# Strassen-Winograd tail of the FFN: bank layout, bias additions and operand copies redistributed across engines

A Trainium2 kernel in raw Bass, reviewed for correctness before it was run.

## The reference

~~~python
import numpy as np
import jax
import jax.numpy as jnp
def _softmax(x, axis=-1):
    return jax.nn.softmax(x, axis=axis)
def _gelu(x):
    return jax.nn.gelu(x, approximate=True)
def _silu(x):
    return jax.nn.silu(x)
def _sigmoid(x):
    return jax.nn.sigmoid(x)
def _layernorm(x, axis=-1, eps=1e-05):
    m = jnp.mean(x, axis=axis, keepdims=True)
    v = jnp.var(x, axis=axis, keepdims=True)
    return (x - m) / jnp.sqrt(v + eps)
def _scatter_add(tgt, idx, src, axis=0):
    return tgt.at[idx].add(src)
def _segment_sum(src, seg, n):
    return jax.ops.segment_sum(src, seg, n)
kernel_name = 'mk_flamingo_gated_d1_seqx_r2_5f55a1'
def setup_inputs(seed: int=0):
    np.random.seed(seed)
    _w = jnp.asarray
    def _rec_inputs():
        import jax
        import jax.numpy as jnp
        _rk = jax.random.key(seed)
        x = -0.000125 + 0.9999 * jax.random.normal(jax.random.fold_in(_rk, 1), (8, 512, 512), jnp.float32)
        _lenS = 512 - jax.random.randint(jax.random.fold_in(_rk, 7), (8,), 0, max(1, 512 // 4) + 1, jnp.int32)
        _lenS2 = 512 - jax.random.randint(jax.random.fold_in(_rk, 8), (8,), 0, max(1, 512 // 4) + 1, jnp.int32)
        _ctx_1024P = jax.random.normal(jax.random.fold_in(_rk, 11), (8, 16, 512), jnp.float32)
        _ctx_1024c = jax.random.dirichlet(jax.random.fold_in(_rk, 511), 0.3 * jnp.ones((16,), jnp.float32), (8, 512))
        _ctx_1024t = jnp.einsum('bsk,bkd->bsd', _ctx_1024c, _ctx_1024P)
        _ctx_1024t = _ctx_1024t * jax.lax.rsqrt(jnp.mean(jnp.square(_ctx_1024t)) + 1e-12) * 0.953939
        ctx_1024 = -1.52775e-05 + 0.999936 * (_ctx_1024t + 0.3 * jax.random.normal(jax.random.fold_in(_rk, 611), (8, 512, 512), jnp.float32))
        _g = jax.random.normal(jax.random.fold_in(_rk, 9001), (2, 1), jnp.float32)
        _g = jnp.sign(_g) * jnp.maximum(jnp.abs(_g), 1.0) + (_g == 0) * 1.0
        g_xattn = _g[0]
        g_ffn = _g[1]
        return (x, ctx_1024, g_xattn, g_ffn)
    x, ctx_1024, g_xattn, g_ffn = _rec_inputs()
    def _L0_xattn_setup():
        import jax, jax.numpy as jnp
        import numpy as np
        N_HEADS = 4
        IN_FEATURES = 512
        def _channel_attention(qm, km, vm, scale):
            b, n, c = qm.shape
            d = c // N_HEADS
            qh = qm.reshape(b, n, N_HEADS, d).transpose(0, 2, 3, 1)
            kh = km.reshape(b, n, N_HEADS, d).transpose(0, 2, 3, 1)
            vh = vm.reshape(b, n, N_HEADS, d).transpose(0, 2, 3, 1)
            scores = jnp.einsum('bhdn,bhen->bhde', qh, kh) * scale
            attn = jax.nn.softmax(scores, axis=-1)
            out = jnp.einsum('bhde,bhen->bhdn', attn, vh)
            return out.transpose(0, 3, 1, 2).reshape(b, n, c)
        key = jax.random.key(seed)
        ks = jax.random.split(key, 20)
        B, HW, C = (2, 8192, 512)
        inp = {'q': jax.random.normal(ks[0], (B, HW, C), dtype=jnp.float32), 'k': jax.random.normal(ks[1], (B, HW, C), dtype=jnp.float32), 'v': jax.random.normal(ks[2], (B, HW, C), dtype=jnp.float32)}
        names = ['wqg', 'bqg', 'wkg', 'bkg', 'wvg', 'bvg', 'wql', 'bql', 'wkl', 'bkl', 'wvl', 'bvl', 'wp', 'bp']
        for i, n in enumerate(names):
            inp[n] = jax.random.normal(ks[3 + i], (C,), dtype=jnp.float32)
        return inp
    _L0_xattn_all = _L0_xattn_setup()
    _L0_xattn_in = {k: v for k, v in _L0_xattn_all.items() if k in ('wqg', 'bqg', 'wkg', 'bkg', 'wvg', 'bvg', 'wql', 'bql', 'wkl', 'bkl', 'wvl', 'bvl', 'wp', 'bp')}
    del _L0_xattn_all
    def _L0_ffn_setup():
        import jax, jax.numpy as jnp
        import numpy as np
        QP = 127.0
        MIN_RANGE = 1e-06
        def _ste_round(x):
            return x + jax.lax.stop_gradient(jnp.round(x) - x)
        def _quant_per_tensor(x):
            scale = jnp.maximum(jnp.max(jnp.abs(x)), MIN_RANGE) / QP
            return (_ste_round(x / scale), scale)
        def _qlinear(x2d, w, b):
            xq, sx = _quant_per_tensor(x2d)
            wq, sw = _quant_per_tensor(w)
            out = jnp.matmul(xq, wq.T) + b[None, :]
            return out * (sw * sx)
        key = jax.random.key(seed)
        k = jax.random.split(key, 5)
        B, N, D, H = (8, 512, 512, 2048)
        return {'x': jax.random.normal(k[0], (B, N, D), dtype=jnp.float32), 'w1': jax.random.normal(k[1], (H, D), dtype=jnp.float32) * 0.02, 'b1': jax.random.normal(k[2], (H,), dtype=jnp.float32) * 0.02, 'w2': jax.random.normal(k[3], (D, H), dtype=jnp.float32) * 0.02, 'b2': jax.random.normal(k[4], (D,), dtype=jnp.float32) * 0.02}
    _L0_ffn_all = _L0_ffn_setup()
    _L0_ffn_in = {k: v for k, v in _L0_ffn_all.items() if k in ('w1', 'b1', 'w2', 'b2')}
    del _L0_ffn_all
    return {'x': x, 'ctx_1024': ctx_1024, 'g_xattn': g_xattn, 'g_ffn': g_ffn, 'L0_xattn_wqg': _L0_xattn_in['wqg'], 'L0_xattn_bqg': _L0_xattn_in['bqg'], 'L0_xattn_wkg': _L0_xattn_in['wkg'], 'L0_xattn_bkg': _L0_xattn_in['bkg'], 'L0_xattn_wvg': _L0_xattn_in['wvg'], 'L0_xattn_bvg': _L0_xattn_in['bvg'], 'L0_xattn_wql': _L0_xattn_in['wql'], 'L0_xattn_bql': _L0_xattn_in['bql'], 'L0_xattn_wkl': _L0_xattn_in['wkl'], 'L0_xattn_bkl': _L0_xattn_in['bkl'], 'L0_xattn_wvl': _L0_xattn_in['wvl'], 'L0_xattn_bvl': _L0_xattn_in['bvl'], 'L0_xattn_wp': _L0_xattn_in['wp'], 'L0_xattn_bp': _L0_xattn_in['bp'], 'L0_ffn_w1': _L0_ffn_in['w1'], 'L0_ffn_b1': _L0_ffn_in['b1'], 'L0_ffn_w2': _L0_ffn_in['w2'], 'L0_ffn_b2': _L0_ffn_in['b2']}
def reference(x, ctx_1024, g_xattn, g_ffn, L0_xattn_wqg, L0_xattn_bqg, L0_xattn_wkg, L0_xattn_bkg, L0_xattn_wvg, L0_xattn_bvg, L0_xattn_wql, L0_xattn_bql, L0_xattn_wkl, L0_xattn_bkl, L0_xattn_wvl, L0_xattn_bvl, L0_xattn_wp, L0_xattn_bp, L0_ffn_w1, L0_ffn_b1, L0_ffn_w2, L0_ffn_b2):
    import jax
    import jax.numpy as jnp
    def _L0_xattn_ref(q, k, v, wqg, bqg, wkg, bkg, wvg, bvg, wql, bql, wkl, bkl, wvl, bvl, wp, bp):
        import jax, jax.numpy as jnp
        import numpy as np
        N_HEADS = 4
        IN_FEATURES = 512
        def _channel_attention(qm, km, vm, scale):
            b, n, c = qm.shape
            d = c // N_HEADS
            qh = qm.reshape(b, n, N_HEADS, d).transpose(0, 2, 3, 1)
            kh = km.reshape(b, n, N_HEADS, d).transpose(0, 2, 3, 1)
            vh = vm.reshape(b, n, N_HEADS, d).transpose(0, 2, 3, 1)
            scores = jnp.einsum('bhdn,bhen->bhde', qh, kh) * scale
            attn = jax.nn.softmax(scores, axis=-1)
            out = jnp.einsum('bhde,bhen->bhdn', attn, vh)
            return out.transpose(0, 3, 1, 2).reshape(b, n, c)
        scale = IN_FEATURES ** (-0.5)
        att_global = _channel_attention(q * wqg + bqg, k * wkg + bkg, v * wvg + bvg, scale)
        att_local = _channel_attention(q * wql + bql, k * wkl + bkl, v * wvl + bvl, scale)
        att = att_global + att_local
        return 2.0 * att * wp + bp
    def _L0_ffn_ref(x, w1, b1, w2, b2):
        import jax, jax.numpy as jnp
        import numpy as np
        QP = 127.0
        MIN_RANGE = 1e-06
        def _ste_round(x):
            return x + jax.lax.stop_gradient(jnp.round(x) - x)
        def _quant_per_tensor(x):
            scale = jnp.maximum(jnp.max(jnp.abs(x)), MIN_RANGE) / QP
            return (_ste_round(x / scale), scale)
        def _qlinear(x2d, w, b):
            xq, sx = _quant_per_tensor(x2d)
            wq, sw = _quant_per_tensor(w)
            out = jnp.matmul(xq, wq.T) + b[None, :]
            return out * (sw * sx)
        B, N, D = x.shape
        h = _qlinear(x.reshape(-1, D), w1, b1)
        h = jax.nn.gelu(h, approximate=False)
        o = _qlinear(h, w2, b2)
        return o.reshape(B, N, -1)
    x = x + jnp.tanh(g_xattn[0]) * _L0_xattn_ref(_layernorm(x, axis=-1), ctx_1024, ctx_1024, L0_xattn_wqg, L0_xattn_bqg, L0_xattn_wkg, L0_xattn_bkg, L0_xattn_wvg, L0_xattn_bvg, L0_xattn_wql, L0_xattn_bql, L0_xattn_wkl, L0_xattn_bkl, L0_xattn_wvl, L0_xattn_bvl, L0_xattn_wp, L0_xattn_bp)
    x = x + jnp.tanh(g_ffn[0]) * _L0_ffn_ref(_layernorm(x, axis=-1), L0_ffn_w1, L0_ffn_b1, L0_ffn_w2, L0_ffn_b2)
    return x
_drawn_inputs = setup_inputs
def setup_inputs(seed=0):
    import zlib
    import numpy as np
    out = dict(_drawn_inputs(seed))
    spreads = {}
    factors = {}
    for name, (base, spread) in spreads.items():
        noise = np.random.default_rng([zlib.crc32(name.encode()), seed]).standard_normal(out[name].shape)
        drawn = base * np.exp(spread * noise) if base else spread * noise
        out[name] = jnp.asarray(drawn.astype(out[name].dtype))
    for name, factor in factors.items():
        out[name] = (out[name] * factor).astype(out[name].dtype)
    return out
~~~

## The kernel before

This version passed the check below.

Parts that the change does not touch are left out, as marked.

~~~python
from contextlib import ExitStack
import concourse.bass as bass
from concourse import mybir
P = 128
F32 = mybir.dt.float32
BF16 = mybir.dt.bfloat16
F16 = mybir.dt.float16
I16 = mybir.dt.int16
ALU = mybir.AluOpType
ACT = mybir.ActivationFunctionType
AX = mybir.AxisListType
EPS = 1e-5
QP = 127.0
MIN_RANGE = 1e-6
MAGIC = 12582912.0
def gated_xattn_ffn(nc, x, ctx, ctxT, gates, cols, turned, b2, rows, blocks, w1T, w2T, out):
    B, N, D = x.shape
    HID = w1T.shape[1]
    NH = D // P
    NT = N // P
    KH = HID // P
    T = B * NT
    SCALE = float(D) ** -0.5
    PIECES = 8
    PW = NH * HID // PIECES
    SLOTS = 3
    CH = 4
    CW = KH // CH * N
    SPILLED = B - SLOTS
    MAXIMA = B * CH - 2 + 2 * KH // CH
    PAIR = 2 * P + 1
    PLAIN = 2
    HK = KH // 2
    HN = N // 2
# ... lines 35 to 40 left out
    spill = nc.dram_tensor("spilled_hidden", (SPILLED * CH, P, CW), F32, kind="Internal").ap()
    with ExitStack() as es:
        def sb(name, shape, dt):
            return es.enter_context(nc.sbuf_tensor(name, shape, dt))
        def sem(name):
            return es.enter_context(nc.semaphore(name))
        X = sb("X", [P, B, NT, D], F32)
# ... lines 48 to 83 left out
        RUNS = NT * NH // 2 - 1
# ... lines 85 to 115 left out
        WQ, BQ, WV, BV = \
            [[colv[:, (4 * g + c) * NH:(4 * g + c + 1) * NH] for g in range(2)] for c in range(4)]
        WP = colv[:, 8 * NH:9 * NH]
        B1 = colv[:, 9 * NH:9 * NH + KH]
        PS = es.enter_context(nc.psum_tensor("PS", [P, 8, 512], F32))
# ... lines 121 to 127 left out
        OUT_BANK = [0, 1, 6, 7]
        def spread(bank):
            return PS[:, bank, 0:P]
        H_BANK = [0, 1, 2, 3, 6, 7]
# ... lines 132 to 195 left out
        def groups(eng, body):
            for g in range(B):
                body(g, g % SLOTS, g // SLOTS, g == B - 1)
        def positions(eng, body):
            for p in range(B):
                body(p, (p + SPILLED) % B, (p + SPILLED) % SLOTS, p // SLOTS, p % 2)
        def place_of(p):
            return (p + SPILLED) % B, (p + SPILLED) % SLOTS
        def numbers(p, rows, k):
            y = ring16[:, place_of(p)[1] * CH + 2 * k:place_of(p)[1] * CH + 2 * k + 2, 0:CW]
            return y.rearrange("p c (k n) -> p c k n", n=N)[:, :, :, HN * rows:HN * rows + HN]
        def own(p, c):
            return blocks_r[:, place_of(p)[1] * CH + c, CW:2 * CW].rearrange("p (k n) -> p k n", n=HN)
        def split(operand):
            return operand.rearrange("p (c k) n -> p c k n", c=2)
        def A11(p):
            return own(p, 0)
        def S1(p):
            return own(p, 1)
        def S2(p):
            return own(p, 2)
        def A12(p):
            return own(p, 3)
        def S4(p):
            return blocks_h[:, 0]
        def S3(p):
            return blocks_h[:, 1 + 2 * (p % 2)]
        def A22(p):
            return blocks_h[:, 2]
        LAST_BANK = {0: 0, 1: 2, 2: 7}
        def bank_of(p, n):
            return LAST_BANK[n] if p == B - 1 else (3 * (p - PLAIN) + n) % 8
        def sums_of(p, n):
            if (p, n) == (B - 1, 0):
                return PS[:, 0:2, 0:HN]
            return PS[:, bank_of(p, n), :].rearrange("p (j n) -> p j n", j=2)
        def order(p):
            first = [(p, 1), (p, 5)] + ([(p - 1, 4)] if p > PLAIN else []) + [(p, 6), (p, 2)]
            return first + ([(p, 3), (p, 7)] if p < B - 1 else [(p, 7), (p, 3), (p, 4)])
        TURN = {product: n + 1 for n, product in enumerate(m for p in range(PLAIN, B) for m in order(p))}
        def count(p):
            return p - PLAIN + 1
        block = es.enter_context(nc.Block())
        @block.sync
        def _(sp):
            def load_x(b):
                sp.dma_start(X[:, b, :, :], x_v[b]).then_inc(x_in[b], 16)
            def load_k(b):
                wait(sp, ks_step, 3 * (b - 1))
                wait(sp, g_done, b - 1)
                k, c = k_flat[b % 2], ctx_v[b].rearrange("p i d -> p (i d)")
                sp.dma_start(k[:, P + 1:P + 1 + RUNS * PAIR].rearrange("p (r e) -> p r e", e=PAIR)[:, :, 0:2 * P],
                             c[:, P:P + RUNS * 2 * P].rearrange("p (r e) -> p r e", e=2 * P)).then_inc(k_in[b % 2], 16)
                sp.dma_start(keys(b, 0, 0, 0), c[:, 0:P]).then_inc(k_in[b % 2], 16)
                sp.dma_start(keys(b, NT - 1, NH // 2 - 1, 1), c[:, NT * D - P:NT * D]).then_inc(k_in[b % 2], 16)
# ... lines 251 to 285 left out
            for g in range(SPILLED):
                for c in range(CH):
                    sp.wait_ge(gelu_done, KH * g + (c + 1) * KH // CH + len(H_BANK))
                    sp.dma_start(spill[g * CH + c], ring[:, (g % SLOTS) * CH + c, :]).then_inc(spilled[g % SLOTS], 16)
            for p in range(B):
                g = (p - 1 + SPILLED) % B
                if p > PLAIN:
                    sp.wait_ge(added, TURN[p - 1, 4])
                    sp.dma_start(out_v[g], X[:, g, :, :]).then_inc(stored, 16)
                if p + SLOTS < B:
                    for c in range(CH):
                        if p < PLAIN:
                            sp.wait_ge(hq_done, KH * p + (c + 1) * KH // CH)
                        elif c == 0:
                            sp.wait_ge(s2_done, count(p))
                            sp.wait_ge(s3_done, count(p))
                            sp.wait_ge(multiplied, TURN[p, 1])
                        elif c == 1:
                            sp.wait_ge(multiplied, TURN[p, 5])
                        elif c == 2:
                            sp.wait_ge(a22_done, count(p))
                            sp.wait_ge(s4_done, count(p))
                            sp.wait_ge(multiplied, TURN[p, 6])
                        else:
                            sp.wait_ge(multiplied, TURN[p, 2])
                        if p == 0 and c == 0:
                            for n in range(SLOTS):
                                sp.wait_ge(spilled[n], 16 * CH * len(range(n, SPILLED, SLOTS)) + 1)
                        sp.dma_start(ring[:, place_of(p)[1] * CH + c, :],
                                     spill[place_of(p + SLOTS)[0] * CH + c]).then_inc(back_in[place_of(p)[1]][c], 16)
                if 1 <= p <= PLAIN:
                    sp.wait_ge(out_done, NT * (p + 2))
                    sp.dma_start(out_v[g], X[:, g, :, :]).then_inc(stored, 16)
            g = place_of(B - 1)[0]
            sp.wait_ge(added, TURN[B - 1, 7])
            sp.dma_start(out_v[g, :, 2:4, HN:D], X[:, g, 2:4, HN:D]).then_inc(stored, 16)
            sp.wait_ge(added, TURN[B - 1, 3])
            sp.dma_start(out_v[g, :, 0:2, :], X[:, g, 0:2, :]).then_inc(stored, 16)
            for j in range(2):
                sp.wait_ge(added, TURN[B - 1, 4] + j)
                sp.dma_start(out_v[g, :, 2 + j, 0:HN], X[:, g, 2 + j, 0:HN]).then_inc(stored, 16)
            sp.wait_ge(stored, 16 * (B - 1 + 4))
        @block.gpsimd
        def _(pool):
            for semaphore in [xqT_done, hm_done, product_done] + spilled + hq_used + [a for c in back_in for a in c]:
                pool.sem_inc(semaphore, 1)
            nc.gpsimd.memset(ident[:, :], 0.0).then_inc(zeroed, 1)
            nc.gpsimd.memset(half[:, :], -0.5).then_inc(consts, 1)
            nc.gpsimd.memset(sel, 0.0).then_inc(zeroed, 1)
            nc.gpsimd.memset(first_row, 0.0).then_inc(zeroed, 1)
# ... lines 336 to 346 left out
            def rstd_x(b):
                pool.wait_ge(aggr_done, 4 * b + 4)
                wait(pool, q_done, 4 * b)
                nc.gpsimd.tensor_scalar(ve1[:, :], mv[:, :, 1], EPS, 1.0, ALU.add, ALU.mult).then_inc(ln_step, 1)
                nc.gpsimd.tensor_scalar(nmean1[:, :], mv[:, :, 0], -1.0, 1.0, ALU.mult, ALU.mult).then_inc(ln_step, 1)
                pool.wait_ge(ln_step, 3 * b + 2)
                nc.gpsimd.tensor_tensor(rstd1[:, :], ve1[:, :], half[:, 0:NT], ALU.pow).then_inc(ln_step, 1)
                pool.wait_ge(ln_step, 3 * b + 3)
                nc.gpsimd.tensor_tensor(nmr1[:, :], nmean1[:, :], rstd1[:, :], ALU.mult).then_inc(nmr_done, 1)
            def key_sum(b):
                pool.wait_ge(k_in[b % 2], key_loads(b))
                wait(pool, sk_done, b)
                total = ksum.rearrange("p (a h) e -> p a h e", a=2)
                nc.gpsimd.tensor_tensor(total, key_tile(b, 0), key_tile(b, 1), ALU.add).then_inc(ks_step, 1)
                for i in range(2, NT):
                    pool.wait_ge(ks_step, 3 * b + i - 1)
                    nc.gpsimd.tensor_tensor(total, total, key_tile(b, i), ALU.add).then_inc(ks_step, 1)
            def key_rows(b):
                pool.wait_ge(kc_done, b - 1)
# ... lines 366 to 373 left out
            def rstd_out(b):
                if b < B - 1:
                    pool.wait_ge(sq_done, 4 * b + 4)
                    nc.gpsimd.tensor_scalar(ve2[:, 4 * b:4 * b + 4], ssq[:, 4 * b:4 * b + 4], 1.0 / D, EPS,
                                            ALU.mult, ALU.add).then_inc(ve_done, 1)
                if b < B - 1:
                    pool.wait_ge(ve_done, b + 1)
# ... lines 381 to 384 left out
            def quantise_w1(q):
                pool.wait_ge(w1_step, 4 * NH + 4)
                w = w_stage[:, q * PW:q * PW + PW]
                nc.gpsimd.tensor_scalar(w, w, ISW1, MAGIC, ALU.mult, ALU.add).then_inc(w1y_done, 1)
                pool.wait_ge(w1y_done, q + 1)
                nc.gpsimd.tensor_scalar(w1q[:, q * PW:q * PW + PW], w, -MAGIC, 1.0, ALU.add, ALU.mult).then_inc(w1q_done, 1)
            pool.wait_ge(consts, 9)
            for b in range(-2, B + 1):
                if b + 2 < B:
                    rstd_x(b + 2)
                if b == B - 2:
# ... lines 396 to 399 left out
                    for i in range(NT):
                        nc.gpsimd.tensor_scalar(y_first[:, i].rearrange("p k d -> p (k d)"), X[:, 0, i, :],
                                                nmean[:, i:i + 1], rstd[:, i:i + 1], ALU.add, ALU.mult).then_inc(yf_done, 1)
                if 1 <= b < B - 1:
                    key_rows(b + 1)
# ... lines 405 to 419 left out
                if 0 <= b < B - 2:
                    weighted(b + 1)
            pool.wait_ge(xs_step, 4)
            nc.gpsimd.tensor_tensor(XROOT, XALL, half[:, 0:1], ALU.pow).then_inc(xs_pow, 1)
            pool.wait_ge(w2_step, 8)
            pool.wait_ge(mxd_done, B)
            for n, q in enumerate(range(CH)):
                w = w_stage[:, q * CW:(q + 1) * CW]
                nc.gpsimd.tensor_scalar(w, w, ISW2, MAGIC, ALU.mult, ALU.add).then_inc(w2y_done, 1)
                pool.wait_ge(w2y_done, n + 1)
                nc.gpsimd.tensor_scalar(w2q[:, q * CW:(q + 1) * CW], w, -MAGIC, 1.0,
                                        ALU.add, ALU.mult).then_inc(w2q_done, 1)
            pool.wait_ge(w2q_done, CH)
            pool.wait_ge(h_done, KH * (B - 2))
            nc.gpsimd.tensor_tensor(T3, B22, B12, ALU.subtract).then_inc(weight_sums, 1)
            pool.wait_ge(weight_sums, 1)
            pool.wait_ge(h_done, KH * (B - 1))
            nc.gpsimd.tensor_tensor(T2, T3, B11, ALU.add).then_inc(weight_sums, 1)
            pool.wait_ge(weight_sums, 2)
            pool.wait_ge(h_done, KH * B)
            nc.gpsimd.tensor_tensor(T4, B21, T2, ALU.subtract).then_inc(weight_sums, 1)
            def add_bias(p):
                for n in range(2):
                    xg = X[:, place_of(p)[0], 2 * n:2 * n + 2, :]
                    nc.gpsimd.tensor_tensor(xg, xg, b2t.rearrange("p (i d) -> p i d", i=1).to_broadcast([P, 2, D]),
                                            ALU.add).then_inc(xb_done, 1)
            def plain_a12(p):
                pool.wait_ge(hy_done, KH * p + KH)
                nc.gpsimd.tensor_copy(split(A12(p)), numbers(p, 0, 1)).then_inc(a12_done, 1)
            def plain_a22(p):
                if p == PLAIN:
                    pool.wait_ge(hq_used[2], PLAIN + 1)
                else:
                    pool.wait_ge(multiplied, TURN[p - 1, 4])
                nc.gpsimd.tensor_copy(split(A22(p)), numbers(p, 1, 1)).then_inc(a22_done, 1)
            pool.wait_ge(b2_done, 1)
            for p in range(PLAIN):
                add_bias(p)
            add_bias(PLAIN)
            for p in range(PLAIN, B):
                plain_a12(p)
                if p + 1 < B:
                    add_bias(p + 1)
                plain_a22(p)
        @block.scalar
        def _(act):
            act.dma_start(row_vectors, rows).then_inc(rows_in, 16)
            act.dma_start(colv[:, :], cols).then_inc(cols_in, 16)
            act.dma_start(tg[:, :], gates.to_broadcast([P, 2])).then_inc(gates_in, 16)
            act.dma_start(acol[:, :], turned).then_inc(blocks_in, 16)
            act.dma_start(rowc[0:64, :], blocks).then_inc(blocks_in, 16)
            act.wait_ge(gates_in, 16)
            nc.scalar.activation(tg[:, :], tg[:, :], ACT.Tanh).then_inc(tanh_ready, 1)
            def squares(b, tiles):
                out = q_sb[0].rearrange("p i h d -> p i (h d)") if b == B - 1 else sq_sb
                if b < B - 1:
                    wait(act, mxd_done, b)
                if b < B - 2:
                    act.wait_ge(x2_done, 4 * b + 4)
                    nc.scalar.activation(nmean[:, 4 * b:4 * b + 4], sums[:, 4 * b:4 * b + 4], ACT.Copy,
                                         scale=-1.0 / D).then_inc(nm_done, 4)
                for i in tiles:
# ... lines 482 to 489 left out
            def weights_out(b):
                act.wait_ge(t_done, b + 1)
                wait(act, c_done, b)
                for g in range(2):
                    nc.scalar.activation(Tn_sb[:, NH * g:NH * g + NH, :], psT[:, NH * g:NH * g + NH, :],
                                         ACT.Copy).then_inc(tn_done, 1)
            def key_copy(b):
                act.wait_ge(sk_done, b + 1)
                act.wait_ge(r_done, b)
                nc.scalar.activation(Rh[0:64, :], psK, ACT.Identity, scale=1.0, bias=acol[0:64, 64:65]).then_inc(kc_done, 1)
            def left_rows(b):
                act.wait_ge(aT_done, b + 1)
                wait(act, r_done, b)
                nc.scalar.activation(L_sb[0:64, :], psA, ACT.Copy).then_inc(L_done, 1)
            def local_out(b):
                wait(act, o_done, 4 * (b - 1))
# ... lines 506 to 521 left out
            def quantise_last_w1():
                act.wait_ge(w1_step, 4 * NH + 4)
                w = w_stage[:, (PIECES - 1) * PW:PIECES * PW]
                nc.scalar.activation(w, w, ACT.Copy, scale=ISW1, bias=MAGIC).then_inc(w1a_step, 1)
                act.wait_ge(w1a_step, 1)
                nc.scalar.activation(w1q[:, (PIECES - 1) * PW:PIECES * PW], w, ACT.Copy, scale=1.0,
# ... lines 528 to 538 left out
            for g in range(2):
                nc.scalar.activation(bvb[:, NH * g:NH * g + NH, :],
                                     BV[g].rearrange("p (h r) -> p h r", r=1).to_broadcast([P, NH, P]),
                                     ACT.Copy).then_inc(scaled, 1)
            nc.scalar.activation(bpt, psC, ACT.Copy, scale=tg[:, 0:1]).then_inc(scaled, 1)
            for b in range(B):
                weights_out(b)
# ... lines 546 to 569 left out
            act.wait_ge(scales, 1)
            def group(g, s, turn, last):
                act.wait_ge(spilled[s], 16 * CH * turn + 1)
                for h in range(KH):
                    c = h // (KH // CH)
                    if h == 0:
                        act.wait_ge(hm_done, turn * (CH * SLOTS) + 1)
                    if g == 1 and h == KH // 2:
                        act.wait_ge(xT_done, 3)
                    if g == 2 and h % (KH // CH) == 0:
                        act.wait_ge(w2q_done, c + 1)
                    act.wait_ge(h_done, KH * g + h + 1)
                    nc.scalar.activation(ring[:, s * CH + c, (h % CH) * N:(h % CH + 1) * N], PS[:, hidden_bank(s, h), :], ACT.Gelu,
                                         scale=SC1, bias=bias1[:, h:h + 1]).then_inc(gelu_done, 1)
            groups(act, group)
            act.wait_ge(h_done, KH * B)
            act.dma_start(b2t, b2.to_broadcast([P, D])).then_inc(b2_in, 16)
            act.wait_ge(hscale, 1)
            for k in range(2 * KH // CH):
                c, n = k // (KH // CH), k % (KH // CH)
                a = N // 2 if k == 0 else 0
                nc.scalar.activation(hq16[:, c, n, a:N], ring[:, (SPILLED % SLOTS) * CH + c, n * N + a:(n + 1) * N],
                                     ACT.Copy, scale=ISH).then_inc(hy_done, 1)
            def chunk(s, turn, c):
                act.wait_ge(back_in[s][c], 16 * turn + 1)
                nc.scalar.activation(ring16[:, s * CH + c, 0:CW], ring[:, s * CH + c, :], ACT.Copy,
                                     scale=ISH).then_inc(hy_done, KH // CH)
            def position(p, g, s, turn, par):
                for c in range(2 if p == 0 else 1, CH):
                    chunk(s, turn, c)
                if p < B - 1:
                    n = (s + 1) % SLOTS
                    chunk(n, turn + (1 if n == SPILLED % SLOTS else 0), 0)
            positions(act, position)
        @block.vector
        def _(dve):
            V = nc.vector
            dve.sem_inc(out_done, 2 * NT)
            def normalise(b):
                dve.wait_ge(nmr_done, b + 1)
                for i in (2, 3):
                    V.tensor_scalar(q_sb[b % 2][:, i].rearrange("p h d -> p (h d)"), X[:, b, i, :], rstd1[:, i:i + 1],
                                    nmr1[:, i:i + 1], ALU.mult, ALU.add).then_inc(q_done, 1)
            def tile_statistics(b, tiles):
                for i in tiles:
                    if i == 0:
                        dve.wait_ge(first_in if b == 0 else x_in[b], 16)
                        wait(dve, aggr_done, 4 * b)
                    if b == 0 and i == 2:
                        dve.wait_ge(x_in[0], 16)
                    V.bn_stats(st[:, i, :], X[:, b, i, :]).then_inc(bn_done, 1)
            def joined_statistics(b):
# ... lines 622 to 665 left out
            def w1_max(pieces):
                for n in pieces:
                    dve.wait_ge(w1_in[n // 4], 16)
                    V.tensor_reduce(w1max[:, n:n + 1], w_stage[:, n * HID // 4:(n + 1) * HID // 4], AX.X, ALU.max,
                                    apply_absolute_value=True).then_inc(w1_step, 1)
            def w1_scale():
                dve.wait_ge(w1_all, 1)
# ... lines 673 to 677 left out
            def w2_max(k):
                dve.wait_ge(w2_in[k // 2], 16 * PIECES // 2)
                V.tensor_reduce(w2max4[:, k:k + 1], w_stage[:, k * CW:(k + 1) * CW], AX.X, ALU.max,
                                apply_absolute_value=True).then_inc(w2_step, 1)
            def reciprocals(b):
                dve.wait_ge(exp_done, 8 * b + 8)
# ... lines 684 to 691 left out
            def half_weighted(g):
                heads = slice(NH * g, NH * g + NH)
                dve.wait_ge(exp_done, NH * g + NH)
                V.reciprocal(rZ[:, heads], Z[:, heads]).then_inc(first_rz if g == 0 else rz_done, 1)
                dve.wait_ge(first_rz if g == 0 else rz_done, 1)
                V.tensor_tensor(rw[:, heads], rZ[:, heads], wp2[:, heads], ALU.mult).then_inc(first_rw if g == 0 else rw_done, 1)
                dve.wait_ge(first_rw if g == 0 else rw_done, 1)
                for j in range(NH * g, NH * g + NH):
                    V.tensor_scalar(E_sb[:, j, :], E_sb[:, j, :], rw[:, j:j + 1], None, ALU.mult).then_inc(en_done, 1)
            def constant_row(b):
                dve.wait_ge(scaled, 2 * NH + 3)
                dve.wait_ge(c_done, b + 1)
                wait(dve, o_done, 4 * b)
                V.tensor_tensor(c_sb, psC, bpt, ALU.add).then_inc(row_done, 1)
            def value_weights(b):
                dve.wait_ge(tn_done, 2 * b + 1)
# ... lines 708 to 849 left out
            def group_max(g, s, c):
                if isinstance(g, int) and g == B - 1 and c >= CH - 2:
                    for k in range(KH // CH):
                        n = (c - (CH - 2)) * (KH // CH) + k
                        dve.wait_ge(gelu_done, KH * B - 2 * KH // CH + n + 1 + len(H_BANK))
                        V.tensor_reduce(hmax[:, B * CH - 2 + n:B * CH - 1 + n],
                                        ring[:, s * CH + c, k * N:(k + 1) * N], AX.X, ALU.max,
                                        apply_absolute_value=True).then_inc(hm_done, 1)
                    return
                dve.wait_ge(gelu_done, KH * g + (c + 1) * KH // CH + len(H_BANK))
                V.tensor_reduce(hmax[:, bass.ds(CH * g + c, 1)], ring[:, s * CH + c, :], AX.X, ALU.max,
                                apply_absolute_value=True).then_inc(hm_done, 1)
            quantise_first()
            x_scale()
# ... lines 864 to 877 left out
            V.reciprocal(ISW2, SW2).then_inc(w2_step, 1)
            def group(g, s, turn, last):
                if g > 1 and not last:
                    quantise_x(g + 1, (s + 1) % SLOTS, turn + (s + 1) // SLOTS)
# ... lines 882 to 897 left out
            V.reciprocal(ISH, SH).then_inc(hscale, 1)
            def finish(p, g, par):
                dve.wait_ge(xb_done, 2 * p + 2)
                for i in range(NT):
                    dve.wait_ge(product_done, NT * p + i + 2)
                    xi = X[:, g, i, :]
                    V.scalar_tensor_tensor(xi, PS[:, par * NT + i, :], SC2, xi, ALU.mult, ALU.add).then_inc(out_done, 1)
            def chunk(p, s, c):
                dve.wait_ge(hy_done, KH * p + (c + 1) * KH // CH)
                if c < CH - 1:
                    dve.wait_ge(hq_used[c], p + 1)
                else:
                    dve.wait_ge(product_done, NT * p + 1)
# ... lines 911 to 915 left out
            V.tensor_copy(hq[:, 0, 0, 0:N // 2], hq16[:, 0, 0, 0:N // 2]).then_inc(hq_half, 1)
            V.scalar_tensor_tensor(SC2, SH, SW2, tg[:, 1:2], ALU.mult, ALU.mult).then_inc(hs_step, 1)
            for k in range(2 * KH // CH):
                c, n = k // (KH // CH), k % (KH // CH)
                a = N // 2 if k == 0 else 0
                dve.wait_ge(hy_done, k + 1)
                V.tensor_copy(hq[:, c, n, a:N], hq16[:, c, n, a:N]).then_inc(hq_done, 1)
            for c in range(2, CH - 1):
                chunk(0, SPILLED % SLOTS, c)
            dve.wait_ge(hs_step, 4)
            dve.wait_ge(b2_in, 16)
            V.tensor_scalar(b2t, b2t, SC2, None, ALU.mult).then_inc(b2_done, 1)
            def plain_a11(p):
                dve.wait_ge(hy_done, KH * p + KH // 2)
                V.tensor_copy(split(A11(p)), numbers(p, 0, 0)).then_inc(a11_done, 1)
            def first_sum(p):
                dve.wait_ge(hy_done, KH * p + KH)
                V.tensor_tensor(split(S1(p)), numbers(p, 1, 0), numbers(p, 1, 1), ALU.add).then_inc(s1_done, 1)
            def second_sum(p):
                dve.wait_ge(s1_done, count(p))
                V.tensor_tensor(split(S2(p)), split(S1(p)), numbers(p, 0, 0), ALU.subtract).then_inc(s2_done, 1)
            def third_sum(p):
                if p == PLAIN:
                    dve.wait_ge(hq_used[1], PLAIN + 1)
                elif p == PLAIN + 1:
                    dve.wait_ge(product_done, NT * PLAIN + 1)
                else:
                    dve.wait_ge(multiplied, TURN[p - 2, 7])
                V.tensor_tensor(split(S3(p)), numbers(p, 0, 0), numbers(p, 1, 0), ALU.subtract).then_inc(s3_done, 1)
            def fourth_sum(p):
                dve.wait_ge(s2_done, count(p))
                if p == PLAIN:
                    dve.wait_ge(hq_used[0], PLAIN + 1)
                else:
                    dve.wait_ge(multiplied, TURN[p - 1, 3])
                V.tensor_tensor(split(S4(p)), numbers(p, 0, 1), split(S2(p)), ALU.subtract).then_inc(s4_done, 1)
            def quarter(p, product, bank, rows, cols):
                g = place_of(p)[0]
                if product == 1:
                    dve.wait_ge(xb_done, 2 * p + 2)
                if product in (2, 3, 7):
                    dve.wait_ge(added, TURN[p, {2: 1, 3: 6, 7: 5}[product]])
                dve.wait_ge(multiplied, TURN[p, product])
                x = X[:, g, 2 * rows:2 * rows + 2, HN * cols:HN * cols + HN]
                V.scalar_tensor_tensor(x, sums_of(p, bank), SC2, x, ALU.mult, ALU.add).then_inc(added, 1)
            def position(p, g, s, turn, par):
                n = p + 1
                if p < PLAIN:
                    chunk(p, s, CH - 1)
                    if n < PLAIN:
                        for c in range(CH - 1):
                            chunk(n, (s + 1) % SLOTS, c)
                    else:
                        plain_a11(n)
                        dve.wait_ge(weight_sums, 2)
                        dve.wait_ge(hq_used[1], PLAIN + 1)
                        V.tensor_tensor(T1, B12, B11, ALU.subtract).then_inc(t1_done, 1)
                        first_sum(n)
                        second_sum(n)
                    finish(p, g, par)
                    return
                quarter(p, 1, 0, 0, 0)
                fourth_sum(p)
                quarter(p, 5, 2, 1, 1)
                third_sum(p)
                if p > PLAIN:
                    quarter(p - 1, 4, 0, 1, 0)
                quarter(p, 6, 0, 0, 1)
                if n < B:
                    plain_a11(n)
                    quarter(p, 2, 1, 0, 0)
                    first_sum(n)
                    quarter(p, 3, 2, 0, 1)
                    second_sum(n)
                    quarter(p, 7, 0, 1, 1)
                else:
                    quarter(p, 2, 1, 0, 0)
                    quarter(p, 7, 0, 1, 1)
                    quarter(p, 3, 2, 0, 1)
                    for j in range(2):
                        dve.wait_ge(multiplied, TURN[p, 4] + j)
                        x = X[:, g, 2 + j, 0:HN]
                        V.scalar_tensor_tensor(x, sums_of(p, 0)[:, j], SC2, x,
                                               ALU.mult, ALU.add).then_inc(added, 1)
            positions(dve, position)
        @block.tensor
        def _(pe):
            def keep_warm(n, bank=2):
                for _ in range(n):
                    nc.tensor.matmul(PS[:, bank, 0:P], ident[:, :], ident[:, :], start=True, stop=True)
            def across(bank, column):
                return nc.tensor.transpose(spread(bank), column.to_broadcast([P, P]), ident[:, :])
            def gram(b):
                pe.wait_ge(k_in[b % 2], key_loads(b))
                pe.wait_ge(q_done, 4 * b + 4)
                for h in range(NH):
                    if h % 2 == 0:
                        wait(pe, x2_done, 4 * (b - 2) + h // 2 + 1)
                    for i in range(NT):
                        first = h % 2 * P
                        mm = nc.tensor.matmul(PS[:, h // 2, h % 2 * (P + 1):h % 2 * (P + 1) + P + 1], q_sb[b % 2][:, i, h, :],
                                              k_sb[b % 2][:, i, h // 2, first:first + P + 1],
                                              start=(i == 0), stop=(i == NT - 1))
                mm.then_inc(g_done, 1)
            def key_sums(b):
                wait(pe, s_done, 8 * b)
                pe.wait_ge(ks_step, 3 * b + 3)
                nc.tensor.matmul(psK, sel, ksum.rearrange("p h e -> p (h e)"), start=True, stop=True).then_inc(sk_done, 1)
            def turn_columns(b):
                pe.wait_ge(a_done, b + 1)
# ... lines 1026 to 1137 left out
            pe.wait_ge(w1v_done, 1)
            def group(g, s, turn, last):
                for h in range(KH):
                    if g == 1 and h == 1:
# ... lines 1142 to 1149 left out
                    for k in range(NH):
# ... lines 1151 to 1154 left out
                        mm = nc.tensor.matmul(PS[:, hidden_bank(s, h), :], w1v[:, k, h * P:(h + 1) * P], xqT[:, s, k, :],
                                              start=(k == 0), stop=(k == NH - 1))
                    mm.then_inc(h_done, 1)
            groups(pe, group)
            pe.wait_ge(w2q_done, 4)
# ... lines 1160 to 1168 left out
            keep_warm(3, 4)
            def plain(p, par):
                pe.wait_ge(out_done, NT * (p + 1))
                for c in range(CH):
# ... lines 1173 to 1175 left out
                    for k, i in pairs:
                        kk = c * (KH // CH) + k
                        if p == 0 and kk == 0 and i == 0:
                            pe.wait_ge(hq_half, 2)
                        elif p == 0 and kk == 0 and i == NT // 2:
                            pe.wait_ge(hq_done, 1)
                        elif i == 0:
                            pe.wait_ge(hq_done, KH * p + kk + 1)
                        mm = nc.tensor.matmul(PS[:, par * NT + i, :], hq[:, c, k, i * P:(i + 1) * P], w2v[:, kk, :],
                                              start=(kk == 0), stop=(kk == KH - 1))
                        if kk == KH - 1:
                            mm.then_inc(product_done, 1)
                    if c < CH - 1:
                        mm.then_inc(hq_used[c], 1)
            def product(p, bank, left, right, start):
                for j in range(2):
                    for k in range(HK):
                        mm = nc.tensor.matmul(sums_of(p, bank)[:, j], left[:, k, j * P:(j + 1) * P], right[:, k, :],
                                              start=(start and k == 0 and (j == 0 or (p, bank) == (B - 1, 0))),
                                              stop=(k == HK - 1), skip_group_check=True)
                    if (p, j) == (B - 1, 0) and right is T4:
                        mm.then_inc(multiplied, 1)
                mm.then_inc(multiplied, 1)
            def product_4(p):
                pe.wait_ge(weight_sums, 3)
                pe.wait_ge(a22_done, count(p))
                pe.wait_ge(added, TURN[p, 7])
                product(p, 0, A22(p), T4, False)
            def product_3(p):
                pe.wait_ge(s4_done, count(p))
                pe.wait_ge(added, TURN[p, 5])
                product(p, 2, S4(p), B22, False)
            def product_7(p):
                pe.wait_ge(s3_done, count(p))
                pe.wait_ge(added, TURN[p, 6])
                product(p, 0, S3(p), T3, False)
            def position(p, g, s, turn, par):
                if p < PLAIN:
                    plain(p, par)
                    return
                if p < PLAIN + 2:
                    pe.wait_ge(out_done, NT * (p + 1))
                else:
                    pe.wait_ge(added, TURN[p - 2, 4])
                pe.wait_ge(a11_done, count(p))
                product(p, 0, A11(p), B11, True)
                pe.wait_ge(t1_done, 1)
                pe.wait_ge(s1_done, count(p))
                product(p, 2, S1(p), T1, True)
                if p > PLAIN:
                    product_4(p - 1)
                pe.wait_ge(s2_done, count(p))
                pe.wait_ge(added, TURN[p, 1])
                product(p, 0, S2(p), T2, False)
                pe.wait_ge(a12_done, count(p))
                product(p, 1, A12(p), B21, True)
                if p < B - 1:
                    product_3(p)
                    product_7(p)
                else:
                    product_7(p)
                    product_3(p)
                    product_4(p)
            positions(pe, position)
_OUT = ((8, 512, 512), "float32")
def kernel(**inputs):
    import numpy as np
    import concourse.bacc as bacc
    from concourse import mybir as mb
    from concourse.bass_utils import run_bass_kernel_spmd as run
    v = {n: np.asarray(a) for n, a in inputs.items()}
    B, N, D = v["x"].shape
    NH = D // P
    def vec(n):
# ... lines 1250 to 1283 left out
    args = [nc.dram_tensor(n, a.shape, mb.dt.from_np(a.dtype), kind="ExternalInput").ap() for n, a in arrays.items()]
    args.append(nc.dram_tensor("out_0", _OUT[0], mb.dt.from_np(np.dtype(_OUT[1])), kind="ExternalOutput").ap())
# ... lines 1286 to 1289 left out
~~~

## The change

The second FFN product runs as plain matmuls for two positions and as seven-product Winograd for the other six. This version frees GpSimd from that tail. The A12 and A22 operand copies move to ScalarE, while the bias additions into `X` and the T4 weight sum move to VectorE. PSUM is simplified to two alternating triples of banks, with the last position's chained product split over banks 4 and 5 so that its final halves can be drained separately.

~~~diff
--- before.py
+++ after.py
@@ -221,15 +221,17 @@
         def S3(p):
             return blocks_h[:, 1 + 2 * (p % 2)]
         def A22(p):
             return blocks_h[:, 2]
-        LAST_BANK = {0: 0, 1: 2, 2: 7}
+        LAST_BANK = (3, 4, 6)
         def bank_of(p, n):
-            return LAST_BANK[n] if p == B - 1 else (3 * (p - PLAIN) + n) % 8
+            return LAST_BANK[n] if p == B - 1 else 3 * (p % 2) + n
         def sums_of(p, n):
-            if (p, n) == (B - 1, 0):
-                return PS[:, 0:2, 0:HN]
+            if (p, n) == (B - 1, 1):
+                return PS[:, 4:6, 0:HN]
             return PS[:, bank_of(p, n), :].rearrange("p (j n) -> p j n", j=2)
+        def quarter_of(p, rows, cols):
+            return X[:, place_of(p)[0], 2 * rows:2 * rows + 2, HN * cols:HN * cols + HN]
         def order(p):
             first = [(p, 1), (p, 5)] + ([(p - 1, 4)] if p > PLAIN else []) + [(p, 6), (p, 2)]
             return first + ([(p, 3), (p, 7)] if p < B - 1 else [(p, 7), (p, 3), (p, 4)])
         TURN = {product: n + 1 for n, product in enumerate(m for p in range(PLAIN, B) for m in order(p))}
@@ -434,34 +436,8 @@
             nc.gpsimd.tensor_tensor(T3, B22, B12, ALU.subtract).then_inc(weight_sums, 1)
             pool.wait_ge(weight_sums, 1)
             pool.wait_ge(h_done, KH * (B - 1))
             nc.gpsimd.tensor_tensor(T2, T3, B11, ALU.add).then_inc(weight_sums, 1)
-            pool.wait_ge(weight_sums, 2)
-            pool.wait_ge(h_done, KH * B)
-            nc.gpsimd.tensor_tensor(T4, B21, T2, ALU.subtract).then_inc(weight_sums, 1)
-            def add_bias(p):
-                for n in range(2):
-                    xg = X[:, place_of(p)[0], 2 * n:2 * n + 2, :]
-                    nc.gpsimd.tensor_tensor(xg, xg, b2t.rearrange("p (i d) -> p i d", i=1).to_broadcast([P, 2, D]),
-                                            ALU.add).then_inc(xb_done, 1)
-            def plain_a12(p):
-                pool.wait_ge(hy_done, KH * p + KH)
-                nc.gpsimd.tensor_copy(split(A12(p)), numbers(p, 0, 1)).then_inc(a12_done, 1)
-            def plain_a22(p):
-                if p == PLAIN:
-                    pool.wait_ge(hq_used[2], PLAIN + 1)
-                else:
-                    pool.wait_ge(multiplied, TURN[p - 1, 4])
-                nc.gpsimd.tensor_copy(split(A22(p)), numbers(p, 1, 1)).then_inc(a22_done, 1)
-            pool.wait_ge(b2_done, 1)
-            for p in range(PLAIN):
-                add_bias(p)
-            add_bias(PLAIN)
-            for p in range(PLAIN, B):
-                plain_a12(p)
-                if p + 1 < B:
-                    add_bias(p + 1)
-                plain_a22(p)
         @block.scalar
         def _(act):
             act.dma_start(row_vectors, rows).then_inc(rows_in, 16)
             act.dma_start(colv[:, :], cols).then_inc(cols_in, 16)
@@ -593,15 +569,28 @@
             def chunk(s, turn, c):
                 act.wait_ge(back_in[s][c], 16 * turn + 1)
                 nc.scalar.activation(ring16[:, s * CH + c, 0:CW], ring[:, s * CH + c, :], ACT.Copy,
                                      scale=ISH).then_inc(hy_done, KH // CH)
-            def position(p, g, s, turn, par):
-                for c in range(2 if p == 0 else 1, CH):
-                    chunk(s, turn, c)
-                if p < B - 1:
-                    n = (s + 1) % SLOTS
-                    chunk(n, turn + (1 if n == SPILLED % SLOTS else 0), 0)
-            positions(act, position)
+            def rows_of(p):
+                for c in range(2 if p == 0 else 0, CH):
+                    chunk(place_of(p)[1], p // SLOTS, c)
+            def plain_a12(p):
+                act.wait_ge(hy_done, KH * p + KH)
+                nc.scalar.activation(split(A12(p)), numbers(p, 0, 1), ACT.Copy).then_inc(a12_done, 1)
+            def plain_a22(p):
+                if p == PLAIN:
+                    act.wait_ge(hq_used[2], PLAIN + 1)
+                else:
+                    act.wait_ge(multiplied, TURN[p - 1, 4])
+                nc.scalar.activation(split(A22(p)), numbers(p, 1, 1), ACT.Copy).then_inc(a22_done, 1)
+            for p in range(PLAIN + 1):
+                rows_of(p)
+            plain_a12(PLAIN)
+            for p in range(PLAIN + 1, B):
+                rows_of(p)
+                plain_a22(p - 1)
+                plain_a12(p)
+            plain_a22(B - 1)
         @block.vector
         def _(dve):
             V = nc.vector
             dve.sem_inc(out_done, 2 * NT)
@@ -948,56 +937,70 @@
                     dve.wait_ge(hq_used[0], PLAIN + 1)
                 else:
                     dve.wait_ge(multiplied, TURN[p - 1, 3])
                 V.tensor_tensor(split(S4(p)), numbers(p, 0, 1), split(S2(p)), ALU.subtract).then_inc(s4_done, 1)
-            def quarter(p, product, bank, rows, cols):
-                g = place_of(p)[0]
-                if product == 1:
-                    dve.wait_ge(xb_done, 2 * p + 2)
-                if product in (2, 3, 7):
-                    dve.wait_ge(added, TURN[p, {2: 1, 3: 6, 7: 5}[product]])
+            def add_bias(p, half):
+                xg = X[:, place_of(p)[0], 2 * half:2 * half + 2, :]
+                V.tensor_tensor(xg, xg, b2t.rearrange("p (i d) -> p i d", i=1).to_broadcast([P, 2, D]),
+                                ALU.add).then_inc(xb_done, 1)
+            def add_quarter(p, product, bank, rows, cols):
                 dve.wait_ge(multiplied, TURN[p, product])
-                x = X[:, g, 2 * rows:2 * rows + 2, HN * cols:HN * cols + HN]
+                x = quarter_of(p, rows, cols)
                 V.scalar_tensor_tensor(x, sums_of(p, bank), SC2, x, ALU.mult, ALU.add).then_inc(added, 1)
+            def plain(p, g, s, par):
+                n = p + 1
+                chunk(p, s, CH - 1)
+                add_bias(p, 0)
+                add_bias(p, 1)
+                if n < PLAIN:
+                    for c in range(CH - 1):
+                        chunk(n, (s + 1) % SLOTS, c)
+                else:
+                    plain_a11(n)
+                    dve.wait_ge(weight_sums, 2)
+                    V.tensor_tensor(T4, B21, T2, ALU.subtract).then_inc(weight_sums, 1)
+                    dve.wait_ge(hq_used[1], PLAIN + 1)
+                    V.tensor_tensor(T1, B12, B11, ALU.subtract).then_inc(t1_done, 1)
+                    first_sum(n)
+                    second_sum(n)
+                    add_bias(n, 0)
+                    add_bias(n, 1)
+                finish(p, g, par)
             def position(p, g, s, turn, par):
                 n = p + 1
                 if p < PLAIN:
-                    chunk(p, s, CH - 1)
-                    if n < PLAIN:
-                        for c in range(CH - 1):
-                            chunk(n, (s + 1) % SLOTS, c)
-                    else:
-                        plain_a11(n)
-                        dve.wait_ge(weight_sums, 2)
-                        dve.wait_ge(hq_used[1], PLAIN + 1)
-                        V.tensor_tensor(T1, B12, B11, ALU.subtract).then_inc(t1_done, 1)
-                        first_sum(n)
-                        second_sum(n)
-                    finish(p, g, par)
+                    plain(p, g, s, par)
                     return
-                quarter(p, 1, 0, 0, 0)
                 fourth_sum(p)
-                quarter(p, 5, 2, 1, 1)
+                dve.wait_ge(xb_done, 2 * p + 2)
+                add_quarter(p, 1, 1, 0, 0)
                 third_sum(p)
+                add_quarter(p, 5, 2, 1, 1)
+                if n < B:
+                    add_bias(n, 0)
                 if p > PLAIN:
-                    quarter(p - 1, 4, 0, 1, 0)
-                quarter(p, 6, 0, 0, 1)
+                    add_quarter(p - 1, 4, 1, 1, 0)
                 if n < B:
                     plain_a11(n)
-                    quarter(p, 2, 1, 0, 0)
+                add_quarter(p, 6, 1, 0, 1)
+                if n < B:
                     first_sum(n)
-                    quarter(p, 3, 2, 0, 1)
+                dve.wait_ge(added, TURN[p, 1])
+                add_quarter(p, 2, 0, 0, 0)
+                if n < B:
                     second_sum(n)
-                    quarter(p, 7, 0, 1, 1)
-                else:
-                    quarter(p, 2, 1, 0, 0)
-                    quarter(p, 7, 0, 1, 1)
-                    quarter(p, 3, 2, 0, 1)
+                    dve.wait_ge(added, TURN[p, 6])
+                    add_quarter(p, 3, 2, 0, 1)
+                    add_bias(n, 1)
+                dve.wait_ge(added, TURN[p, 5])
+                add_quarter(p, 7, 1, 1, 1)
+                if n == B:
+                    dve.wait_ge(added, TURN[p, 6])
+                    add_quarter(p, 3, 2, 0, 1)
                     for j in range(2):
                         dve.wait_ge(multiplied, TURN[p, 4] + j)
                         x = X[:, g, 2 + j, 0:HN]
-                        V.scalar_tensor_tensor(x, sums_of(p, 0)[:, j], SC2, x,
-                                               ALU.mult, ALU.add).then_inc(added, 1)
+                        V.scalar_tensor_tensor(x, sums_of(p, 1)[:, j], SC2, x, ALU.mult, ALU.add).then_inc(added, 1)
             positions(dve, position)
         @block.tensor
         def _(pe):
             def keep_warm(n, bank=2):
@@ -1190,26 +1193,26 @@
             def product(p, bank, left, right, start):
                 for j in range(2):
                     for k in range(HK):
                         mm = nc.tensor.matmul(sums_of(p, bank)[:, j], left[:, k, j * P:(j + 1) * P], right[:, k, :],
-                                              start=(start and k == 0 and (j == 0 or (p, bank) == (B - 1, 0))),
+                                              start=(start and k == 0 and (j == 0 or (p, bank) == (B - 1, 1))),
                                               stop=(k == HK - 1), skip_group_check=True)
                     if (p, j) == (B - 1, 0) and right is T4:
                         mm.then_inc(multiplied, 1)
                 mm.then_inc(multiplied, 1)
             def product_4(p):
                 pe.wait_ge(weight_sums, 3)
                 pe.wait_ge(a22_done, count(p))
                 pe.wait_ge(added, TURN[p, 7])
-                product(p, 0, A22(p), T4, False)
+                product(p, 1, A22(p), T4, False)
             def product_3(p):
                 pe.wait_ge(s4_done, count(p))
                 pe.wait_ge(added, TURN[p, 5])
                 product(p, 2, S4(p), B22, False)
             def product_7(p):
                 pe.wait_ge(s3_done, count(p))
                 pe.wait_ge(added, TURN[p, 6])
-                product(p, 0, S3(p), T3, False)
+                product(p, 1, S3(p), T3, False)
             def position(p, g, s, turn, par):
                 if p < PLAIN:
                     plain(p, par)
                     return
@@ -1217,19 +1220,19 @@
                     pe.wait_ge(out_done, NT * (p + 1))
                 else:
                     pe.wait_ge(added, TURN[p - 2, 4])
                 pe.wait_ge(a11_done, count(p))
-                product(p, 0, A11(p), B11, True)
+                product(p, 1, A11(p), B11, True)
                 pe.wait_ge(t1_done, 1)
                 pe.wait_ge(s1_done, count(p))
                 product(p, 2, S1(p), T1, True)
                 if p > PLAIN:
                     product_4(p - 1)
                 pe.wait_ge(s2_done, count(p))
                 pe.wait_ge(added, TURN[p, 1])
-                product(p, 0, S2(p), T2, False)
+                product(p, 1, S2(p), T2, False)
                 pe.wait_ge(a12_done, count(p))
-                product(p, 1, A12(p), B21, True)
+                product(p, 0, A12(p), B21, True)
                 if p < B - 1:
                     product_3(p)
                     product_7(p)
                 else:
~~~

## The check

The check is the build for the chip, then a run in the instruction-level simulator with its race detector on. The run must end, and the outputs must be finite and agree with the reference within bounds. The ways it can end:

A. it passes
B. a data race: two accesses to the same memory (SBUF, PSUM or DRAM) that nothing orders, a PSUM bank conflict among them
C. a semaphore race: a wait that different increments can meet, or an increment or clear that is not ordered with a wait and can change what the wait sees
D. deadlock or hang: instructions wait on each other for ever, whether the build finds the cycle, the simulator stops, or the run times out
E. NaN or inf turns up in an output or on the way
F. wrong values: finite, but they differ from the reference by more than the check allows
G. a read of memory that was never written or still holds another tile's data, or an access out of bounds
H. the build refuses the kernel: no space, an operand or instruction that the hardware rules do not allow, or a check of the builder such as low-precision accumulation
I. the chip stops the program with an error

## The review, before the run

**PSUM banks.** Positions 2, 4 and 6 use banks 0-2. Positions 3 and 5 use 3-5. Position 7 uses 3, 4+5 and 6.
- Position 2 waits `out_done` 12 (8 preset plus `finish(0)`), which frees banks 0-3. Position 3 waits 16, which frees 4-7.
- From position 4 on, PE waits `added, TURN[p - 2, 4]`, the last addition of the previous user of that triple. Bank 6 was last read by `finish(1)`.
- The chain 1, 6, 7, 4 is now n=1, the pair 5, 3 is n=2 and product 2 is n=0. PE and DVE agree on every call.
- For `(B - 1, 1)` both halves set `start`, as two banks require. Elsewhere only j=0 does, and j=1 finds cleared bits. Safe.

**Order of `added` and `multiplied`.** DVE adds 1, 5, (p-1,4), 6, 2, 3, 7, and for the last position 2, 7, 3, 4, 4. This matches `order(p)`. Repeated updates of one quarter wait on TURN of products 1, 6 and 5. The final stores still match.

**ScalarE.** `rows_of` yields the same chunk sequence as before, and turn `p // SLOTS` equals the old expression.
- `plain_a12` waits its own `hy_done` to `KH * p + KH`, so the in-place conversion has finished before the second half of the ring chunk is overwritten.
- `plain_a22(p)` waits `multiplied, TURN[p - 1, 4]`, or `hq_used[2]` = 3 at position 2.

**Deadlock.** `rows_of(p)` needs the reload issued in SP trip p-3. That trip needs `a22_done` count(p-3), which ScalarE produced before `rows_of(p-1)`. It also needs TURN[p-3,2], whose A12 is earlier still. `plain_a22(p-1)` waits for a product in PE position p-1, whose A11 and S1 need only `rows_of(p-1)`. No cycle.

**T4 and `weight_sums`.** GpSimd increments twice. DVE waits 2 and then makes the third increment, so no wait can be met by the wrong one. The dropped `h_done, KH * B` wait is covered: DVE has waited on `hy_done`, which ScalarE raises only after that same wait.

**`xb_done`.** It reaches 2, 6, 8, … 16, and the waits `2 * p + 2` are covered.

**Numerics.** The copied operands and T4 are the same small integers. The `[2, 4, 256]` patterns on ScalarE look legal. An integer-typed source for Copy is a small residual risk.

**`b2t`: least trusted.** DVE scales it in place with `V.tensor_scalar(b2t, b2t, SC2, None, ALU.mult).then_inc(b2_done, 1)`. The old reader was GpSimd, behind `pool.wait_ge(b2_done, 1)`. That wait is deleted, and the new DVE `add_bias` has none, so nothing shown waits on `b2_done` any more.

The first reader is `add_bias(0, 0)` in `plain`, straight after `chunk(p, s, CH - 1)`. The visible waits between writer and reader are `hy_done` >= 16, raised by ScalarE, and `product_done` >= 1, preset by GpSimd. Neither follows from completion of the `b2t` write. The omitted lines of `chunk` cannot hold a `b2_done` wait, because `chunk` also runs before the increment and would hang.

The pair is therefore a read after write on one engine, ordered only by program order. The Trainium skill's VectorE page says the pipeline drain does not make such a pair safe without a semaphore, though it also says one intervening VectorE operation removes the stale read on silicon. The chunk copies intervene here. A race detector that works from semaphores gives no credit for that.

The kernel itself waits on same-engine results everywhere else visible: `s1_done` before `second_sum`, `s2_done` before `fourth_sum` with other work between, `hs_step` before SC2 is used, and `added` before a quarter is reread. This is the only visible DVE dependency without such a wait.

In a simulator that executes in order the values would probably be right, so the expected symptom is a reported race on `b2t`. If the detector treats one engine's instructions as ordered, the version passes.

Chances: A 0.17, B 0.73, C 0.02, D 0.02, E 0.01, F 0.02, G 0.01, H 0.02, I 0.00

Forecast: B

## The result

The version failed with a data race.

~~~text
RaceCondition: Single-core race (core 0)
READ(small) without proper synchronization with prior op WRITE(small) which is DVE instruction #489, but this READ is only synchronized with DVE instructions through #479.
Prior Instruction I-2178 : DVE TensorScalarPtr wait:S[b2_in]>=16 out=[dt.float32@small_set:[[528, 128], [1, 512]]] in=[dt.float32@small_set:[[528, 128], [1, 512]], dt.float32@sc_set+18:[[24, 128], [1, 1]]] op0=AluOpType.mult reverse0=False op1=AluOpType.bypass reverse1=False apply_transpose=False is_tensor_scalar_addr=False is_scalar_tensor_tensor=False is_tensor_tensor_scan=False negate_second_output=False  update:S[b2_done]++1
Current Instruction I-2182 : DVE TensorTensor out=[dt.float32@X_set+10240:[[16384, 128], [1, 1024]]] in=[dt.float32@X_set+10240:[[16384, 128], [1, 1024]], dt.float32@small_set:[[528, 128], [0, 2], [1, 512]]] op=AluOpType.add  update:S[xb_done]++1
~~~

## The repair

A later version passed the same check. Against the failing version:

~~~diff
--- before.py
+++ after.py
@@ -994,18 +994,19 @@
                 dve.wait_ge(added, TURN[p, 5])
                 add_quarter(p, 7, 1, 1, 1)
                 if n == B:
                     dve.wait_ge(added, TURN[p, 6])
                     add_quarter(p, 3, 2, 0, 1)
                     for j in range(2):
                         dve.wait_ge(multiplied, TURN[p, 4] + j)
                         x = X[:, g, 2 + j, 0:HN]
                         V.scalar_tensor_tensor(x, sums_of(p, 1)[:, j], SC2, x, ALU.mult, ALU.add).then_inc(added, 1)
+            dve.wait_ge(b2_done, 1)
             positions(dve, position)
         @block.tensor
         def _(pe):
             def keep_warm(n, bank=2):
                 for _ in range(n):
                     nc.tensor.matmul(PS[:, bank, 0:P], ident[:, :], ident[:, :], start=True, stop=True)
             def across(bank, column):
                 return nc.tensor.transpose(spread(bank), column.to_broadcast([P, P]), ident[:, :])
             def gram(b):
~~~

## Why

The fault is a read after write on `b2t` with both instructions on VectorE and no semaphore wait that orders them.

The writer is `V.tensor_scalar(b2t, b2t, SC2, None, ALU.mult).then_inc(b2_done, 1)`, unchanged by the diff. Before the change the bias additions were on GpSimd, behind `pool.wait_ge(b2_done, 1)`. The change deletes that wait and moves `add_bias` into the VectorE block, where it reads `b2t` with no wait of its own. After it, no shown line waits on `b2_done`.

The message matches this pair:

- I-2178 writes `small` and carries `update:S[b2_done]++1`.
- I-2182 reads `small` with the pattern `[0, 2], [1, 512]`, which is `b2t` broadcast to `[P, 2, D]`.
- Its output starts at `X_set+10240`. One batch of `X` takes NT * D = 4 * 512 = 2048 elements, so 10240 is batch 5, rows 0:2. `place_of(0)` gives (0 + 5) % 8 = 5, so the instruction is `add_bias(0, 0)`, the first reader of the scaled bias.

In code order, the scaling comes first, then `positions(dve, position)`. Its first trip runs `plain` for position 0: `chunk(p, s, CH - 1)`, then `add_bias(p, 0)`. The waits visible in that chunk are `hy_done`, raised by ScalarE, and `product_done` to 1, which GpSimd presets. Neither depends on the scaling having finished.

The tool counts the write as DVE instruction #489 and finds the read synchronised only through #479. Going back from #489, the `hq_done` loop issues 2 * 16 / 4 = 8 copies and `chunk` runs once, for c = 2. If that chunk counts as one instruction and bare waits count as none, #479 is the instruction that writes `SC2`, and the last self-wait is `dve.wait_ge(hs_step, 4)`. The body of `chunk` is left out, so this reading fits but is not proved.

The repair is one line, `dve.wait_ge(b2_done, 1)`, placed just before `positions(dve, position)`. `b2_done` is raised once in the shown code, when the scaling completes, so value 1 means the scaled row is in place. VectorE takes its instructions in order, so this wait stands before every `add_bias`. No shown line writes `b2t` again. One wait therefore covers all the readers.

It cures the fault rather than silencing the check, because it orders the read after completion of the write. No other line of the kernel changes, and the repaired version passed. So the bank layout, the operand copies on ScalarE, the T4 move and the order of `added` contributed no failure that this check sees.

The evidence does not settle whether the value read would have been wrong. The run stopped on the ordering, not on numbers.

## On a chip

Harm on a chip is possible in principle: the Trainium skill's page "VectorE: DVE Perf Modes" says the pipeline drain does not make a same-engine read after write safe without a semaphore. The same page measured that one intervening VectorE operation removes the stale read, and `chunk(p, s, CH - 1)` stands between the two here, so the values may well have come out right. No chip run is shown.

## The review in hindsight

The review forecast B and named the pair that the tool reported, down to the first reader: "The first reader is `add_bias(0, 0)` in `plain`, straight after `chunk(p, s, CH - 1)`."

The deciding step was to follow a deleted wait to the semaphore's remaining users: "That wait is deleted, and the new DVE `add_bias` has none, so nothing shown waits on `b2_done` any more." It then checked that the waits in between do not imply completion of the write.

It also argued about the lines left out. `chunk` runs before the increment as well, with c = 2, so an unconditional `b2_done` wait inside it would hang. A wait reached only for c = 3 was not excluded by that argument; the tool message settles that none ordered the pair.

What kept some probability on A was whether the detector orders one engine's instructions by program order. The kernel's own self-waits, `s1_done` before `second_sum` among them, pointed against that, and the review used them.

Its clearances of the banks, `added`, `weight_sums` and `xb_done` agree with a one-line repair that passed.

## What to carry to other kernels

When a reader moves onto the engine of its writer, the wait that guarded it must move too, or another wait or an explicit drain must be shown to cover it, because the race check did not accept program order on VectorE as completion of an earlier write. For each wait that a change deletes, search for the remaining waits on that semaphore. One that is still raised and never waited on marks a result whose readers may have lost their order. Here a single wait placed after the write and ahead of the readers on that engine ordered all of them. Before relying on one wait, check that it precedes every reader, that no other engine reads the buffer without its own wait, and that the buffer is not written again.
